# A change to a kernel

A Trainium2 kernel in raw Bass. Each change is traced through the code before it is run; then its result is given, and at the end why.

## The inputs

The reference program's inputs, by name, type and shape:

~~~text
x: float32 [8, 512, 2048]
itok_B_3_7: int32 [8]
L0_cond_weight: float32 [8, 2048, 2048]
L0_ffn_W_res: float32 [16, 2048]
L0_ffn_W_pre: float32 [4, 2048]
L0_ffn_W_post: float32 [4, 2048]
L0_ffn_H_res_base: float32 [4, 4]
L0_ffn_H_pre_base: float32 [4]
L0_ffn_H_post_base: float32 [4]
L0_ffn_gate: float32 [1]
L0_ffn_W_branch: float32 [512, 512]
~~~

## The kernel

This version passes the check below. Parts that the changes do not touch are left out, as marked.

~~~python
from contextlib import ExitStack
import numpy as np
import concourse.bass as bass
from concourse import mybir
F32 = mybir.dt.float32
F32R = mybir.dt.float32r
I32 = mybir.dt.int32
ACT = mybir.ActivationFunctionType
ALU = mybir.AluOpType
AX = mybir.AxisListType.X
P = 128
BATCHES, TOKENS, DIM = 8, 512, 2048
ADAPTERS = 8
STREAMS = 4
C = DIM // STREAMS
TILES = TOKENS // P
CHUNKS = DIM // P
UNIT_CHUNKS = 2
PASS_UNITS = CHUNKS // UNIT_CHUNKS
UNITS = STREAMS * PASS_UNITS
LO_SLOTS = 4
HI_SLOTS = 4
AHEAD = 2
NRES = STREAMS * STREAMS
NLOGIT = NRES + 2 * STREAMS
GATE = NLOGIT
MIX_PAIRS = TILES * 2
OUT_SLOTS = 4
RMS_EPS = 1.1920929e-07
TAU = 0.1
BLOCKS = 2
FAST = 24
FIRST_X = 3
CONSTANTS_AT = 6
WARM_UP = 40
VECTOR_SUBS = (0, 1)
GPSIMD_SUBS = tuple(U for U in range(UNITS) if U not in VECTOR_SUBS)
VS, GS = len(VECTOR_SUBS), len(GPSIMD_SUBS)
TURN_AT = {True: (0, 1, 2, 3), False: (1, 5, 8, 11)}
PROJECT_AT = {True: (1, 2, 3, 4), False: (4, 8, 11, 15)}
SPLIT_AT = {True: (0, 0, 1, 1), False: (1, 3, 4, 6)}
GATHER_AT = 5
RMS_AT = 0
STATS_AT = 3
BLOCK_AT = (3, 12)
FAST_AT = ((5, 12), (13, 20))
FINAL_AT = 20
PRE_AT = (8, 12, 16, 24)
PRE_T_AT = (10, 14, 23, 26)
PRE_SPLIT_AT = (11, 15, 24, 27)
Y_AT = (13, 17, 25, 28)
MIX_AT = (21, 22, 24, 25, 26, 27, 29, 30)
RESIDUAL_AT = (14, 15, 16, 17, 24, 25, 26, 27)
STORE_AT = (23, 24, 26, 27, 28, 29, 31, 31)
DVE_STEPS = 404 + BLOCKS * FAST * 6
ASKS, DONES = 9, 10
END_VECTOR = (((0, 0), (0, 1)), ((1, 0), (1, 1)), ((2, 0), (2, 1)), ((3, 0),))
END_TENSOR = ((0, 2), (1, 2), (2, 2), (3, 1), (3, 2))
END_GPSIMD_TERMS = TILES * STREAMS - 2
PARTS = 2
W_PARTS = X_PARTS = UNIT_CHUNKS * PARTS
ROWMAX, LOG, SUM, COLMAX, A, B, INV = range(7)
def build(nc, xt, xn, wt, ids, wall, base, wb, out):
    ctx = ExitStack()
    with ctx:
        def sb(name, shape, dt=F32):
            return ctx.enter_context(nc.sbuf_tensor(name, shape, dt))
        def ps(name, shape):
            return ctx.enter_context(nc.psum_tensor(name, shape, F32))
        def sem(name):
            return ctx.enter_context(nc.semaphore(name))
        def raw_and_low(name, shape):
            place = nc.sbuf_base
            raw = sb(name + "_raw", shape)
            assert nc.sbuf_base - place == int(np.prod(shape[1:])) * 4
            return raw, nc.alloc_sbuf_tensor_at(name + "_lo", shape, F32R, offset=place)
        x_hi = sb("x_hi", [P, CHUNKS, TOKENS], F32R)
        x_raw, x_lo = raw_and_low("x", [P, CHUNKS, TOKENS])
        w_raw, w_lo = raw_and_low("w", [P, LO_SLOTS, UNIT_CHUNKS, C])
        w_hi = sb("w_hi", [P, HI_SLOTS, UNIT_CHUNKS, C], F32R)
        cond = sb("cond", [P, 2, STREAMS, TILES, C])
        piece = sb("piece", [P, OUT_SLOTS, 2, C])
        cond_t = sb("cond_t", [P, 2, TOKENS], F32R)
        xpre = sb("xpre", [P, C])
        xpre_t = sb("xpre_t", [P, 2, C], F32R)
# ... lines 86 to 93 left out
        logit = sb("logit", [P, TILES, NLOGIT])
        kern = sb("kern", [P, TILES * NRES])
        work = sb("work", [P, TILES * NRES])
        vec = sb("vec", [P, 7, TILES * STREAMS])
        ssq = sb("ssq", [P, TILES, STREAMS])
        gate = sb("gate", [P, 3])
        end_out = x_raw
        end_c, end_term = cond[:, 1, :, :, :], cond[:, 0, :, :, :]
        end_diagonal = w_raw[:].rearrange("p s k c -> p (s k) c")
        assert BATCHES % 2 == 0 and CHUNKS == TILES * STREAMS and LO_SLOTS * UNIT_CHUNKS >= len(END_TENSOR)
        acc = [ps(f"acc{t}", [P, C]) for t in range(TILES)]
        logit_ps = ps("logit_ps", [P, C])
        turn_ps = ps("turn_ps", [P, C])
        y_ps = [ps(f"y_ps{i}", [P, C]) for i in range(2)]
        end_bank = acc + [y_ps[0]]
        w_in = [sem(f"w_in{i}") for i in range(LO_SLOTS)]
        x_in = [sem(f"x_in{i}") for i in range(PASS_UNITS)]
        base_in, wall_in, wb_in = sem("base_in"), sem("wall_in"), sem("wb_in")
        const_hi, const_ready = sem("const_hi"), sem("const_ready")
        ident_zero, ident_ready = sem("ident_zero"), sem("ident_ready")
        w_hi_ready = sem("w_hi_ready")
        w_lo_vector, w_lo_gpsimd = sem("w_lo_vector"), sem("w_lo_gpsimd")
        x_hi_ready, x_lo_ready = sem("x_hi_ready"), sem("x_lo_ready")
        unit_done = sem("unit_done")
        acc_done = sem("acc_done")
        cond_ready = sem("cond_ready")
        acc_free = sem("acc_free")
        turn_done = sem("turn_done")
        cond_hi_ready, cond_lo_ready = sem("cond_hi_ready"), sem("cond_lo_ready")
        project_done = sem("project_done")
        logit_copied, logit_gathered = sem("logit_copied"), sem("logit_gathered")
        stats_read = sem("stats_read")
        act_ask, act_done = sem("act_ask"), sem("act_done")
        gate_exp, gate_ready = sem("gate_exp"), sem("gate_ready")
        pre_ready, pre_turned = sem("pre_ready"), sem("pre_turned")
        pre_hi_ready, pre_lo_ready = sem("pre_hi_ready"), sem("pre_lo_ready")
        y_ready = sem("y_ready")
        pre_weighed, pre_copied = sem("pre_weighed"), sem("pre_copied")
        y_weighed, base_added = sem("y_weighed"), sem("base_added")
        matrix_ready, diagonal_ready = sem("matrix_ready"), sem("diagonal_ready")
        terms_ready, terms_added = sem("terms_ready"), sem("terms_added")
        summed, summed_copied = sem("summed"), sem("summed_copied")
        step = sem("step")
# ... lines 137 to 139 left out
        block = ctx.enter_context(nc.Block())
        def wait_unit(eng, b, unit):
            n, u = divmod(unit, PASS_UNITS)
            if isinstance(b, int) and b * UNITS + unit < 0:
                return
            if u < PASS_UNITS - 1:
                eng.wait_ge(unit_done, (b * STREAMS + n) * (PASS_UNITS - 1) + u + 1)
            else:
                eng.wait_ge(acc_done, (b * STREAMS + n + 1) * TILES)
        def turned_jobs(plan, n, at):
            return [k for k, when in enumerate(plan[n == 0]) if when == at]
        def batches(eng, body, ending):
            for b in range(BATCHES):
                body(b, b % 2, b > 0)
            ending()
        @block.sync
        def _(sp):
            def index(value):
                return value if isinstance(value, int) else sp.snap(value)
            def adapter_of(b):
                return sp.value_load(ids[0:1, bass.ds(b, 1)], min_val=0, max_val=ADAPTERS - 1)
            def load_weights(adapter, b, unit):
                slot = unit % LO_SLOTS
                place = index(adapter * UNITS + unit % UNITS)
                wait_unit(sp, b, unit - LO_SLOTS)
                sp.dma_start(w_raw[:, slot, :, :],
                             wt[bass.ds(place, 1), :, :]
                             .rearrange("a p (k c) -> (a p) k c", k=UNIT_CHUNKS)
                             ).then_inc(w_in[slot], 16)
            def load_x(b, u, pieces_of=None):
                place = index(b * PASS_UNITS + u)
                if pieces_of is not None:
                    count = index(pieces_of * 2 * 16)
                wait_unit(sp, b - 1, 3 * PASS_UNITS + u)
                if pieces_of is not None:
                    for slot in range(OUT_SLOTS):
                        sp.wait_ge(stored[slot], count)
                sp.dma_start(x_raw[:, 2 * u:2 * u + 2, :],
                             xt[bass.ds(place, 1), :, :]
                             .rearrange("a p (k s) -> (a p) k s", k=UNIT_CHUNKS)
                             ).then_inc(x_in[u], 16)
            def load_last_residual(q):
                wait_unit(sp, BATCHES - 1, 3 * PASS_UNITS + q)
                sp.dma_start(end_out[:, 2 * q:2 * q + 2, :], rows(xn, (BATCHES - 1) * MIX_PAIRS + q)
                             ).then_inc(x_in[q], 16)
            def ending():
                load_last_residual(MIX_PAIRS - 1)
                for q in range(MIX_PAIRS):
                    t, p = divmod(q, 2)
                    streams = [(t, 2 * p), (t, 2 * p + 1)]
                    for n, group in enumerate(END_VECTOR):
                        if group[0] in streams:
                            sp.wait_ge(mixed, 1 + (BATCHES - 1) * MIX_PAIRS + n + 1)
                    for n, stream in enumerate(END_TENSOR):
                        if stream in streams:
                            sp.wait_ge(summed_copied, n + 1)
                    if q == MIX_PAIRS - 1:
                        sp.wait_ge(mixed, 1 + (BATCHES - 1) * MIX_PAIRS + len(END_VECTOR) + 1)
                    elif p == 1:
                        sp.wait_ge(terms_added, (t + 1) * STREAMS)
                    sp.dma_start(rows(out, (BATCHES - 1) * MIX_PAIRS + q),
                                 end_out[:, 2 * q:2 * q + 2, :]).then_inc(stored[q % OUT_SLOTS], 16)
            def rows(t, place):
                return t[bass.ds(place, 1), :, :].rearrange("a p (s c) -> (a p) s c", s=2)
            def body(b, parity, end):
                last = isinstance(b, int) and b == BATCHES - 1
                adapter = adapter_of(b)
                if not end:
                    for u in range(PASS_UNITS):
                        load_x(b, u)
                        if u < AHEAD + 2:
                            load_weights(adapter, b, u)
                        if u == 0:
                            sp.dma_start(base_sb[:], base.to_broadcast([P, NLOGIT + 1])
                                         ).then_inc(base_in, 16)
                    sp.dma_start(wall_raw, wall).then_inc(wall_in, 16)
                    sp.dma_start(wb_raw, wb).then_inc(wb_in, 16)
                else:
                    load_x(b, PASS_UNITS - 1)
                for U in range(UNITS):
                    unit = U + AHEAD + 1
                    if unit < UNITS and (end or U > 0):
                        load_weights(adapter, b, unit)
                    if not last:
                        if unit == UNITS - 1:
                            following = adapter_of(b + 1)
                        if unit >= UNITS:
                            load_weights(following, b, unit)
                    for q in range(MIX_PAIRS):
                        slot, use = q % OUT_SLOTS, q // OUT_SLOTS
                        if end and U == STORE_AT[q]:
                            place = index((b - 1) * MIX_PAIRS + q)
                            sp.wait_ge(mixed, 1 + (b - 1) * MIX_PAIRS + q + 1)
                            sp.dma_start(rows(out, place), piece[:, slot, :, :]
                                         ).then_inc(stored[slot], 16)
                        if end and U == RESIDUAL_AT[q]:
                            place = index((b - 1) * MIX_PAIRS + q)
                            if use > 0:
                                sp.wait_ge(stored[slot], ((b - 1) * 2 + 1) * 16)
                            sp.dma_start(piece[:, slot, :, :], rows(xn, place)
                                         ).then_inc(residual_in[slot], 16)
                    if not last and U > 3 * PASS_UNITS:
                        load_x(b + 1, U - 3 * PASS_UNITS - 1,
                               pieces_of=b if end and U == UNITS - 1 else None)
                    if last and U > 3 * PASS_UNITS:
                        load_last_residual(U - 3 * PASS_UNITS - 1)
            batches(sp, body, ending)
            for slot in range(OUT_SLOTS):
                sp.wait_ge(stored[slot], BATCHES * 2 * 16)
        @block.gpsimd
        def _(pool):
            nc.gpsimd.memset(ident[:], 0.0).then_inc(ident_zero, 1)
            pool.wait_ge(ident_zero, 1)
            nc.gpsimd.affine_select(out=ident[:], in_=ident[:], compare_op=ALU.not_equal,
                                    fill=1.0, base=0, pattern=[[-1, P]],
                                    channel_multiplier=1).then_inc(ident_ready, 1)
            def w_low(b, unit):
                pool.wait_ge(w_hi_ready, b * UNITS + unit + 1)
                lo, hi = unit % LO_SLOTS, unit % HI_SLOTS
                for k in range(UNIT_CHUNKS):
                    for part in range(PARTS):
                        cols = slice(part * C // PARTS, (part + 1) * C // PARTS)
                        nc.gpsimd.tensor_tensor(w_lo[:, lo, k, cols], w_raw[:, lo, k, cols],
                                                w_hi[:, hi, k, cols].bitcast(F32), ALU.subtract
                                                ).then_inc(w_lo_gpsimd, 1)
            def x_low(b, u):
                pool.wait_ge(x_hi_ready, b * PASS_UNITS + u + 1)
                for k in range(2 * u, 2 * u + 2):
                    for part in range(PARTS):
                        cols = slice(part * TOKENS // PARTS, (part + 1) * TOKENS // PARTS)
                        nc.gpsimd.tensor_tensor(x_lo[:, k, cols], x_raw[:, k, cols],
                                                x_hi[:, k, cols].bitcast(F32), ALU.subtract
                                                ).then_inc(x_lo_ready, 1)
            def ending():
                first_tile = (BATCHES - 1) * TILES
                def pre_low(t):
                    pool.wait_ge(pre_hi_ready, first_tile + t + 1)
                    pool.wait_ge(pre_copied, t + 1)
                    nc.gpsimd.tensor_tensor(xpre_t[:, 1, :], xpre[:],
                                            xpre_t[:, 0, :].bitcast(F32), ALU.subtract
                                            ).then_inc(pre_lo_ready, 1)
                def add_y(t):
                    for i in range(STREAMS):
                        plane = t * STREAMS + i
                        pool.wait_ge(x_in[plane // 2], (BATCHES + 1) * 16)
                        pool.wait_ge(y_weighed, plane + 1)
                        nc.gpsimd.tensor_tensor(end_out[:, plane, :], end_out[:, plane, :],
                                                end_term[:, i, t, :], ALU.add
                                                ).then_inc(base_added, 1)
                def mix_stream(t):
                    plane = (t + 1) * STREAMS - 1
                    pool.wait_ge(base_added, plane + 1)
                    for j in range(min(STREAMS, END_GPSIMD_TERMS - t * STREAMS)):
                        pool.wait_ge(terms_ready, t * STREAMS + j + 1)
                        if j > 0:
                            pool.wait_ge(terms_added, t * STREAMS + j)
                        nc.gpsimd.tensor_tensor(end_out[:, plane, :], end_out[:, plane, :],
                                                end_term[:, j, t, :], ALU.add
                                                ).then_inc(terms_added, 1)
                pre_low(0)
                for t in range(TILES):
                    if t + 1 < TILES:
                        pre_low(t + 1)
                    add_y(t)
                for t in range(TILES):
                    mix_stream(t)
            def body(b, parity, end):
                last = isinstance(b, int) and b == BATCHES - 1
                for U in range(UNITS):
                    if U + AHEAD in GPSIMD_SUBS:
                        w_low(b, U + AHEAD)
                    if end and U < 2:
                        x_low(b, PASS_UNITS - 2 + U)
                    if U >= 3 * PASS_UNITS + 2 and not last:
                        x_low(b + 1, U - 3 * PASS_UNITS - 2)
            batches(pool, body, ending)
        @block.scalar
        def _(act):
            nc.scalar.preload_act_table_set("natural_log_exp_and_others")
            def w_high(b, unit):
                act.wait_ge(w_in[unit % LO_SLOTS],
                            (b * (UNITS // LO_SLOTS) + unit // LO_SLOTS + 1) * 16)
                wait_unit(act, b, unit - HI_SLOTS)
                nc.scalar.activation(w_hi[:, unit % HI_SLOTS, :, :],
                                     w_raw[:, unit % LO_SLOTS, :, :], ACT.Copy
                                     ).then_inc(w_hi_ready, 1)
            def x_high(b, u):
                act.wait_ge(x_in[u], (b + 1) * 16)
                ks = slice(2 * u, 2 * u + 2)
                nc.scalar.activation(x_hi[:, ks, :], x_raw[:, ks, :], ACT.Copy
                                     ).then_inc(x_hi_ready, 1)
            def evacuate(b, parity, n, t):
                done = (b * STREAMS + n) * TILES + t + 1
                act.wait_ge(acc_done, done)
                if n == 0 and t == 0 and not (isinstance(b, int) and b == 0):
                    act.wait_ge(stats_read, b)
                if n == 0 and not (isinstance(b, int) and b < 2):
                    act.wait_ge(mixed, 1 + (b - 1) * MIX_PAIRS)
                nc.scalar.activation(cond[:, parity, n, t, :], acc[t][:], ACT.Copy
                                     ).then_inc(cond_ready, 1)
                act.wait_ge(cond_ready, done)
                nc.scalar.activation(acc[t][:], acc[t][:], ACT.Square,
                                     accum_out=ssq[:, t, n:n + 1]).then_inc(acc_free, 1)
            def tile_of_previous_pass(b, parity, n, t):
                if n > 0:
                    evacuate(b, parity, n - 1, t)
                else:
                    evacuate(b - 1, 1 - parity, STREAMS - 1, t)
            def ending():
                b, c = BATCHES, BATCHES - 1
                first_tile, job = c * TILES, (BATCHES * STREAMS - 1) * TILES
                asks, dones = c * ASKS, c * DONES
                def weigh(o, i, weight, signal):
                    nc.scalar.activation(o, i, ACT.Copy, scale=weight).then_inc(signal, 1)
                def split_pre(t):
                    act.wait_ge(pre_turned, first_tile + t + 1)
                    if t > 0:
                        act.wait_ge(y_ready, first_tile + t)
                    nc.scalar.activation(xpre_t[:, 0, :], y_ps[t % 2][:], ACT.Copy
                                         ).then_inc(pre_hi_ready, 1)
                    if t > 0:
                        act.wait_ge(pre_lo_ready, first_tile + t)
                    nc.scalar.activation(xpre[:], y_ps[t % 2][:], ACT.Copy
                                         ).then_inc(pre_copied, 1)
                def weigh_streams(t):
                    for j in range(STREAMS):
                        weigh(end_term[:, j, t, :], end_c[:, j, t, :],
                              logit[:, t, NRES + j:NRES + j + 1], pre_weighed)
                def weigh_y(t):
                    act.wait_ge(y_ready, first_tile + t + 1)
                    for i in range(STREAMS):
                        weigh(end_term[:, i, t, :], acc[t][:],
                              logit[:, t, NRES + STREAMS + i:NRES + STREAMS + i + 1], y_weighed)
                def mix_weight(t, i, j):
                    return kern[:, t * NRES + i * STREAMS + j:][:, 0:1]
                def diagonal(n, j):
                    t, i = END_TENSOR[n]
                    weigh(end_diagonal[:, n, j * P:(j + 1) * P], ident[:],
                          mix_weight(t, i, j), diagonal_ready)
                def term(t, j):
                    if j == 0:
                        act.wait_ge(base_added, (t + 1) * STREAMS)
                    weigh(end_term[:, j, t, :], end_c[:, j, t, :], mix_weight(t, 3, j),
                          terms_ready)
                def copy_sum(n):
                    t, i = END_TENSOR[n]
                    act.wait_ge(summed, n + 1)
                    nc.scalar.activation(end_out[:, t * STREAMS + i, :], end_bank[n][:], ACT.Copy
                                         ).then_inc(summed_copied, 1)
# ... lines 389 to 391 left out
                for k in range(C // P):
                    act.wait_ge(turn_done, job + k + 1)
                    if k == 1:
                        act.wait_ge(y_ready, first_tile)
                    else:
                        act.wait_ge(project_done, job + max(0, k - 1))
                    nc.scalar.activation((cond_t, xpre_t)[k % 2][:, 0, :],
# ... lines 399 to 428 left out
            def split_turned(job):
                act.wait_ge(turn_done, job + 1)
                if not (isinstance(job, int) and job == 0):
                    act.wait_ge(project_done, job)
                nc.scalar.activation(cond_t[:, 0, :], turn_ps[:], ACT.Copy
                                     ).then_inc(cond_hi_ready, 1)
            def answer(asked, o, i, func, scale=1.0):
                act.wait_ge(act_ask, asked)
                nc.scalar.activation(o, i, func, scale=scale).then_inc(act_done, 1)
            def copy_logits(b):
                act.wait_ge(project_done, b * STREAMS * TILES)
                nc.scalar.activation(xpre[0:2 * NLOGIT, :], logit_ps[0:2 * NLOGIT, :],
                                     ACT.Copy).then_inc(logit_copied, 1)
            def answer_rms(asks, dones):
                answer(asks + 1, vec[:, 1, 0:TILES], vec[:, 0, 0:TILES], ACT.Ln)
                act.wait_ge(act_done, dones + 1)
                nc.scalar.activation(vec[:, 2, 0:TILES], vec[:, 1, 0:TILES], ACT.Exp,
                                     scale=-0.5).then_inc(act_done, 1)
            def answer_softmaxes(asks):
                heads = logit[:, :, NRES:NLOGIT]
                answer(asks + 2, heads, heads, ACT.Exp)
            def answer_log_step(asks, k):
                ask = asks + (3 if k == 0 else 6)
                if k > 0:
                    answer(ask, vec[:, LOG, :], vec[:, SUM, :], ACT.Ln)
                    ask = ask + 1
                answer(ask, work[:], work[:], ACT.Exp)
                answer(ask + 1, vec[:, LOG, :], vec[:, SUM, :], ACT.Ln)
                answer(ask + 2, work[:], work[:], ACT.Exp)
            def body(b, parity, end):
                last = isinstance(b, int) and b == BATCHES - 1
                if not end:
                    for u in range(FIRST_X):
                        x_high(b, u)
                        if u < AHEAD:
                            w_high(b, u)
                asks, dones = (b - 1) * ASKS, (b - 1) * DONES
                for U in range(UNITS):
                    n, u = divmod(U, PASS_UNITS)
                    if u == 0 and (n > 0 or end):
                        tile_of_previous_pass(b, parity, n, TILES - 1)
                    if U + AHEAD < UNITS:
                        w_high(b, U + AHEAD)
                    elif not last:
                        w_high(b + 1, U + AHEAD - UNITS)
                    for k in turned_jobs(SPLIT_AT, n, u):
                        if n > 0 or end:
                            split_turned((b * STREAMS + n - 1) * TILES + k)
                    if end and U == RMS_AT:
                        answer_rms(asks, dones)
                    if end and U == STATS_AT - 1:
                        copy_logits(b)
                    if end and U < 2:
                        x_high(b, PASS_UNITS - 2 + U)
                    if not last and U >= 3 * PASS_UNITS + 2:
                        x_high(b + 1, U - 3 * PASS_UNITS - 2)
                    if not end and U + AHEAD in range(FIRST_X, PASS_UNITS):
                        x_high(b, U + AHEAD)
                    if not end and U == CONSTANTS_AT:
                        act.wait_ge(wall_in, 16)
                        nc.scalar.activation(wall_sb[:, :, 0:NLOGIT], wall_raw, ACT.Copy
                                             ).then_inc(const_hi, 1)
                        act.wait_ge(wb_in, 16)
                        nc.scalar.activation(wb_sb[:, 0, :, :], wb_raw, ACT.Copy
                                             ).then_inc(const_hi, 1)
                        act.wait_ge(base_in, 16)
                        nc.scalar.activation(gate[:, 0:1], base_sb[:, GATE:GATE + 1], ACT.Exp,
                                             scale=-1.0).then_inc(gate_exp, 1)
                    if end and U == STATS_AT:
                        answer_softmaxes(asks)
                    if end and U in BLOCK_AT:
                        answer_log_step(asks, BLOCK_AT.index(U))
                    for t in range(TILES):
                        if end and U == PRE_SPLIT_AT[t]:
                            act.wait_ge(pre_turned, (b - 1) * TILES + t + 1)
                            if t > 0:
                                act.wait_ge(y_ready, (b - 1) * TILES + t)
                            nc.scalar.activation(xpre_t[:, 0, :], y_ps[t % 2][:], ACT.Copy
                                                 ).then_inc(pre_hi_ready, 1)
                    if u == PASS_UNITS - 1:
                        for t in range(TILES - 1):
                            evacuate(b, parity, n, t)
            batches(act, body, ending)
        @block.vector
        def _(dve):
            def w_low(b, unit):
                dve.wait_ge(w_hi_ready, b * UNITS + unit + 1)
                lo, hi = unit % LO_SLOTS, unit % HI_SLOTS
                nc.vector.tensor_tensor(w_lo[:, lo, :, :], w_raw[:, lo, :, :],
                                        w_hi[:, hi, :, :].bitcast(F32), ALU.subtract
                                        ).then_inc(w_lo_vector, 1)
            def x_low(b, u):
                dve.wait_ge(x_hi_ready, b * PASS_UNITS + u + 1)
                ks = slice(2 * u, 2 * u + 2)
                nc.vector.tensor_tensor(x_lo[:, ks, :], x_raw[:, ks, :],
                                        x_hi[:, ks, :].bitcast(F32), ALU.subtract
                                        ).then_inc(x_lo_ready, X_PARTS)
            def constants():
                dve.wait_ge(const_hi, 2)
                nc.vector.tensor_tensor(wall_sb[:, :, NLOGIT:2 * NLOGIT], wall_raw,
                                        wall_sb[:, :, 0:NLOGIT].bitcast(F32), ALU.subtract
                                        ).then_inc(const_ready, 1)
                nc.vector.tensor_tensor(wb_sb[:, 1, :, :], wb_raw,
                                        wb_sb[:, 0, :, :].bitcast(F32), ALU.subtract
                                        ).then_inc(const_ready, 1)
                dve.wait_ge(ident_ready, 1)
                nc.vector.tensor_tensor(pair_sum[:], ident[0:2 * NLOGIT, 0:NLOGIT],
                                        ident[0:2 * NLOGIT, NLOGIT:2 * NLOGIT], ALU.add
                                        ).then_inc(const_ready, 1)
                dve.wait_ge(gate_exp, 1)
                nc.vector.tensor_scalar(gate[:, 1:2], gate[:, 0:1], 1.0, None, ALU.add
                                        ).then_inc(gate_ready, 1)
                dve.wait_ge(gate_ready, 1)
                nc.vector.reciprocal(gate[:, 1:2], gate[:, 1:2]).then_inc(gate_ready, 1)
                dve.wait_ge(gate_ready, 2)
                nc.vector.tensor_scalar(gate[:, 2:3], gate[:, 1:2], -1.0, 1.0, ALU.mult,
                                        ALU.add).then_inc(mixed, 1)
                dve.wait_ge(mixed, 1)
            def turned_low(job):
                dve.wait_ge(cond_hi_ready, job + 1)
                nc.vector.tensor_tensor(cond_t[:, 1, :], turn_ps[:],
                                        cond_t[:, 0, :].bitcast(F32), ALU.subtract
                                        ).then_inc(cond_lo_ready, 1)
            def body(b, parity, end, alone=False):
                first = not end
                last = isinstance(b, int) and b == BATCHES - 1
                c = b - 1
                count = [0]
                def mark(ins):
                    ins.then_inc(step, 1)
                    count[0] += 1
                    return count[0]
                def after(number):
                    dve.wait_ge(step, c * DVE_STEPS + number)
                def link(ins):
                    after(mark(ins))
                asked = [0, 0]
                def ask(ins, dones=1):
                    ins.then_inc(act_ask, 1)
                    asked[1] += dones
                    dve.wait_ge(act_done, c * DONES + asked[1])
# ... lines 570 to 579 left out
                def small(k):
                    return vec[:, k, :].rearrange("p (t i) -> p t i", i=STREAMS)
                def over_rows(k):
                    return small(k).unsqueeze(3).to_broadcast([P, TILES, STREAMS, STREAMS])
                def over_columns(k):
                    return small(k).unsqueeze(2).to_broadcast([P, TILES, STREAMS, STREAMS])
                def mean_square():
                    dve.wait_ge(acc_free, b * STREAMS * TILES)
                    link(reduce(vec[:, 0, 0:TILES], ssq[:], AX, ALU.add))
                    nc.vector.tensor_scalar(vec[:, 0, 0:TILES], vec[:, 0, 0:TILES], 1.0 / DIM,
                                            RMS_EPS, ALU.mult, ALU.add).then_inc(act_ask, 1)
                    asked[1] += 2
                def statistics():
                    dve.wait_ge(act_done, c * DONES + asked[1])
                    ms, r0, t = vec[:, 0, 0:TILES], vec[:, 2, 0:TILES], vec[:, 4, 0:TILES]
                    link(tt(t, r0, r0, ALU.mult))
                    link(tt(t, t, ms, ALU.mult))
                    link(nc.vector.tensor_scalar(t, t, -0.5, 1.5, ALU.mult, ALU.add))
                    link(tt(vec[:, 5, 0:TILES], r0, t, ALU.mult))
                    dve.wait_ge(logit_gathered, b)
                    tt(logit[:], turn_ps[:, 0:TILES * NLOGIT].rearrange(
                        "p (t l) -> p t l", l=NLOGIT),
                       vec[:, 5, 0:TILES].unsqueeze(2).to_broadcast([P, TILES, NLOGIT]),
                       ALU.mult).then_inc(stats_read, 1)
                    dve.wait_ge(stats_read, b)
                    link(tt(logit[:], logit[:],
                            base_sb[:, 0:NLOGIT].unsqueeze(1).to_broadcast([P, TILES, NLOGIT]),
                            ALU.add))
                    link(reduce(head, heads, AX, ALU.max))
                    tt(heads, heads, head_b, ALU.subtract).then_inc(act_ask, 1)
                    asked[1] += 1
                    z = logit[:, :, 0:NRES]
                    link(nc.vector.tensor_scalar(z, z, 1.0 / TAU, None, ALU.mult))
                def softmaxes():
                    dve.wait_ge(act_done, c * DONES + asked[1] - 1)
                    link(reduce(head, heads, AX, ALU.add))
                    link(nc.vector.reciprocal(vec[:, A, 0:2 * TILES], vec[:, A, 0:2 * TILES]))
                    link(tt(heads, heads, head_b, ALU.mult))
                def log_step(k):
# ... lines 619 to 626 left out
                    link(reduce(small(ROWMAX), source, AX, ALU.max))
                    tt(work_r, source, over_rows(ROWMAX), ALU.subtract).then_inc(act_ask, 1)
                    asked[1] += 1
                    if k == 0:
# ... lines 631 to 687 left out
                def pre_low(t):
                    dve.wait_ge(pre_hi_ready, c * TILES + t + 1)
                    nc.vector.tensor_tensor(xpre_t[:, 1, :], y_ps[t % 2][:],
                                            xpre_t[:, 0, :].bitcast(F32), ALU.subtract
                                            ).then_inc(pre_lo_ready, 1)
                def mix(t, p):
# ... lines 694 to 697 left out
                    for j in range(STREAMS + 1):
                        for s in range(2):
                            i = 2 * p + s
                            if j < STREAMS:
                                source = cond[:, 1 - parity, j, t, :]
                                weight = kern[:, t * NRES + i * STREAMS + j:][:, 0:1]
                            else:
                                source = y_ps[t % 2][:]
                                weight = logit[:, t, NRES + STREAMS + i:][:, 0:1]
# ... lines 707 to 713 left out
                            if j == STREAMS and s == 1:
                                ins.then_inc(mixed, 1)
                            else:
                                written[s] = mark(ins)
                def share_ending():
                    for k in range(C // P):
# ... lines 720 to 722 left out
                        nc.vector.tensor_tensor(parts[:, 1, :], (turn_ps, y_ps[0])[k % 2][:],
                                                parts[:, 0, :].bitcast(F32), ALU.subtract
                                                ).then_inc(cond_lo_ready, 1)
                        if k == 2:
# ... lines 727 to 732 left out
                    def add_term(t, i, j):
                        plane = end_out[:, t * STREAMS + i, :]
                        return nc.vector.scalar_tensor_tensor(
                            out=plane, in0=end_c[:, j, t, :],
                            scalar=kern[:, t * NRES + i * STREAMS + j:][:, 0:1],
                            in1=plane, op0=ALU.mult, op1=ALU.add)
                    for group in END_VECTOR:
                        dve.wait_ge(base_added, max(t * STREAMS + i for t, i in group) + 1)
                        written = {}
                        for j in range(STREAMS):
                            for stream in group:
# ... lines 744 to 746 left out
                                if j == STREAMS - 1 and stream == group[-1]:
                                    ins.then_inc(mixed, 1)
                                else:
                                    written[stream] = mark(ins)
                    dve.wait_ge(terms_added, END_GPSIMD_TERMS)
                    for k in range(END_GPSIMD_TERMS, TILES * STREAMS):
                        ins = add_term(TILES - 1, STREAMS - 1, k % STREAMS)
                        if k < TILES * STREAMS - 1:
                            link(ins)
                        else:
                            ins.then_inc(mixed, 1)
                if alone:
                    share_ending()
                    return
                if first:
                    for u in range(FIRST_X):
                        x_low(b, u)
                        if u < AHEAD:
                            w_low(b, u)
                for U in range(UNITS):
                    n, u = divmod(U, PASS_UNITS)
                    if U + AHEAD in VECTOR_SUBS:
                        w_low(b, U + AHEAD)
                    if not last and U + AHEAD >= UNITS:
                        w_low(b + 1, U + AHEAD - UNITS)
                    if first and U + AHEAD in range(FIRST_X, PASS_UNITS):
                        x_low(b, U + AHEAD)
                    if first and U == CONSTANTS_AT:
                        constants()
                    for k in turned_jobs(SPLIT_AT, n, u):
                        if n > 0 or end:
                            turned_low((b * STREAMS + n - 1) * TILES + k)
                    if not end:
                        continue
                    if U == RMS_AT:
                        mean_square()
                    if U == STATS_AT:
                        statistics()
                    for t in range(TILES):
                        if U == PRE_SPLIT_AT[t]:
                            pre_low(t)
                    for k in range(BLOCKS):
                        if U == BLOCK_AT[k]:
                            log_step(k)
                        start, stop = FAST_AT[k]
                        if start <= U < stop:
                            fast_steps(FAST * (U + 1 - start) // (stop - start)
                                       - FAST * (U - start) // (stop - start))
                    if U == FINAL_AT:
                        final_matrix()
                    for q in range(MIX_PAIRS):
                        if U == MIX_AT[q]:
                            mix(q // 2, q % 2)
                    for t in range(TILES):
                        if U == PRE_AT[t]:
                            pre(t)
                if end:
                    assert count[0] == DVE_STEPS, count[0]
            batches(dve, body, lambda: body(BATCHES, 0, True, alone=True))
        @block.tensor
        def _(pe):
            def half_unit(b, U, half):
                n, u = divmod(U, PASS_UNITS)
                if half:
                    pass
                elif U in VECTOR_SUBS:
                    pe.wait_ge(w_lo_vector, b * VS + VECTOR_SUBS.index(U) + 1)
                else:
                    pe.wait_ge(w_lo_gpsimd, (b * GS + GPSIMD_SUBS.index(U) + 1) * W_PARTS)
                if n == 0 and not half:
                    pe.wait_ge(x_lo_ready, (b * PASS_UNITS + u + 1) * X_PARTS)
                for t in range(half * TILES // 2, (half + 1) * TILES // 2):
                    if u == 0 and not (n == 0 and isinstance(b, int) and b == 0):
                        pe.wait_ge(acc_free, (b * STREAMS + n - 1) * TILES + t + 1)
                    rows = slice(t * P, (t + 1) * P)
                    for k in range(UNIT_CHUNKS):
                        chunk = UNIT_CHUNKS * u + k
                        wh, wl = w_hi[:, U % HI_SLOTS, k, :], w_lo[:, U % LO_SLOTS, k, :]
                        xh, xl = x_hi[:, chunk, rows], x_lo[:, chunk, rows]
                        for m, (stationary, moving) in enumerate(((xh, wh), (xh, wl), (xl, wh))):
                            mm = nc.tensor.matmul(acc[t][:], stationary, moving,
                                                  start=(chunk == 0 and m == 0),
                                                  stop=(chunk == CHUNKS - 1 and m == 2))
                    if u == PASS_UNITS - 1:
                        mm.then_inc(acc_done, 1)
                if half and u < PASS_UNITS - 1:
                    mm.then_inc(unit_done, 1)
            def turn(source, plane_job, k):
                if k == 0:
                    pe.wait_ge(cond_ready, plane_job + TILES)
                if not (isinstance(plane_job, int) and plane_job + k == 0):
                    pe.wait_ge(cond_lo_ready, plane_job + k)
                for t in range(TILES):
                    mm = nc.tensor.transpose(turn_ps[:, t * P:(t + 1) * P],
                                             source[:, t, k * P:(k + 1) * P], ident[:])
                mm.then_inc(turn_done, 1)
            def project(n, k, job, parts=cond_t):
                pe.wait_ge(cond_lo_ready, job + 1)
                chunk = n * (C // P) + k
                nc.tensor.matmul(logit_ps[0:2 * NLOGIT, :], wall_sb[:, chunk, :],
                                 parts[:, 0, :], start=(chunk == 0), stop=False,
                                 skip_group_check=True)
                mm = nc.tensor.matmul(logit_ps[0:NLOGIT, :], wall_sb[:, chunk, 0:NLOGIT],
                                      parts[:, 1, :], start=False, stop=(chunk == CHUNKS - 1),
                                      skip_group_check=True)
                mm.then_inc(project_done, 1)
            def gather(b):
                pe.wait_ge(logit_copied, b)
                for t in range(TILES):
                    mm = nc.tensor.matmul(turn_ps[:, t * NLOGIT:(t + 1) * NLOGIT],
                                          xpre[0:2 * NLOGIT, t * P:(t + 1) * P], pair_sum[:],
                                          start=True, stop=True)
                mm.then_inc(logit_gathered, 1)
            def turn_pre(c, t):
                tile = c * TILES + t
                pe.wait_ge(pre_ready, tile + 1)
                pe.wait_ge(mixed, 1 + c * MIX_PAIRS + max(0, t - 1) * 2)
                for k in range(C // P):
                    cols = slice(k * P, (k + 1) * P)
                    mm = nc.tensor.transpose(y_ps[t % 2][:, cols], xpre[:, cols], ident[:])
                mm.then_inc(pre_turned, 1)
            def branch(c, t, bank):
                pe.wait_ge(pre_lo_ready, c * TILES + t + 1)
                for k in range(C // P):
                    cols = slice(k * P, (k + 1) * P)
                    high, low = xpre_t[:, 0, cols], xpre_t[:, 1, cols]
                    for m, (stationary, half) in enumerate(((high, 0), (high, 1), (low, 0))):
                        mm = nc.tensor.matmul(bank[:], stationary, wb_sb[:, half, k, :],
                                              start=(k == 0 and m == 0),
                                              stop=(k == C // P - 1 and m == 2))
                mm.then_inc(y_ready, 1)
            def ending():
                first_tile, job = (BATCHES - 1) * TILES, (BATCHES * STREAMS - 1) * TILES
                def turn_last(k):
                    if k == 0:
                        pe.wait_ge(cond_ready, job + TILES - 1)
                    if k == 1:
                        pe.wait_ge(mixed, 1 + (BATCHES - 1) * MIX_PAIRS)
                    else:
                        pe.wait_ge(cond_lo_ready, job + max(0, k - 1))
                    for t in range(TILES):
                        if k == 0 and t == TILES - 1:
                            pe.wait_ge(cond_ready, job + TILES)
                        mm = nc.tensor.transpose((turn_ps, y_ps[0])[k % 2][:, t * P:(t + 1) * P],
                                                 end_c[:, STREAMS - 1, t, k * P:(k + 1) * P],
                                                 ident[:])
                    mm.then_inc(turn_done, 1)
                def turn_terms(t):
                    pe.wait_ge(pre_weighed, (t + 1) * STREAMS)
                    if t > 1:
                        pe.wait_ge(pre_copied, t - 1)
                    for k in range(C // P):
                        cols = slice(k * P, (k + 1) * P)
                        for j in range(STREAMS):
                            mm = nc.tensor.matmul(y_ps[t % 2][:, cols], end_term[:, j, t, cols],
                                                  ident[:], start=(j == 0),
                                                  stop=(j == STREAMS - 1))
                    mm.then_inc(pre_turned, 1)
                turn_last(0)
                for k in range(C // P):
                    if k + 1 < C // P:
                        turn_last(k + 1)
                    project(STREAMS - 1, k, job + k, (cond_t, xpre_t)[k % 2])
                gather(BATCHES)
                pe.wait_ge(acc_free, BATCHES * STREAMS * TILES)
                turn_terms(0)
                for t in range(TILES):
                    if t + 1 < TILES:
                        turn_terms(t + 1)
                    branch(BATCHES - 1, t, acc[t])
                for n, (t, i) in enumerate(END_TENSOR):
                    pe.wait_ge(base_added, (t + 1) * STREAMS)
                    nc.tensor.matmul(end_bank[n][:], ident[:], end_out[:, t * STREAMS + i, :],
                                     start=True, stop=False)
                for n, (t, i) in enumerate(END_TENSOR):
                    for j in range(STREAMS):
                        pe.wait_ge(diagonal_ready, n * STREAMS + j + 1)
                        mm = nc.tensor.matmul(end_bank[n][:],
                                              end_diagonal[:, n, j * P:(j + 1) * P],
                                              end_c[:, j, t, :], start=False,
                                              stop=(j == STREAMS - 1))
                    mm.then_inc(summed, 1)
            def body(b, parity, end):
                for H in range(2 * UNITS):
                    U, half = divmod(H, 2)
                    n = U // PASS_UNITS
                    half_unit(b, U, half)
                    if n > 0 or end:
                        job = (b * STREAMS + n - 1) * TILES
                        plane, side = (n - 1, parity) if n > 0 else (STREAMS - 1, 1 - parity)
                        at = H % (2 * PASS_UNITS)
                        for k in turned_jobs(PROJECT_AT, n, at):
                            project(plane, k, job + k)
                        for k in turned_jobs(TURN_AT, n, at):
                            if n == 1 and k == 0 and not end:
                                pe.wait_ge(const_ready, 3)
                            if n == 1 and k == 0 and end:
                                pe.wait_ge(stats_read, b)
                            turn(cond[:, side, plane, :, :], job, k)
                    if end and H == GATHER_AT:
                        gather(b)
                    for t in range(TILES):
                        if end and half and U == PRE_T_AT[t]:
                            turn_pre(b - 1, t)
                        if end and half and U == Y_AT[t]:
                            branch(b - 1, t, y_ps[t % 2])
            pe.wait_ge(ident_ready, 1)
            for _ in range(WARM_UP):
                nc.tensor.transpose(turn_ps[:, 0:P], ident[:], ident[:])
            batches(pe, body, ending)
def kernel(x, itok_B_3_7, L0_cond_weight, L0_ffn_W_res, L0_ffn_W_pre, L0_ffn_W_post,
# ... lines 958 to 980 left out
    args = [nc.dram_tensor(name, a.shape, mybir.dt.from_np(a.dtype), kind="ExternalInput").ap()
            for name, a in arrays.items()]
    out = nc.dram_tensor("out", (BATCHES * MIX_PAIRS, P, 2 * C), F32, kind="ExternalOutput").ap()
# ... lines 984 to 988 left out
~~~

## The check

Each version is built for the chip and then run in the instruction-level simulator with its race detector on. The run must end, and the outputs must be finite and agree with the reference within bounds. A version can fail by a data race, a semaphore race, a deadlock, NaN or inf, wrong values, a read of memory that it has not written, or a refusal by the build. The simulator fills memory that was never written with NaN and refuses most reads of bytes that still belong to an earlier tile. The race detector takes semaphore waits and drains, with what follows from them, as order. Queue order serves between TensorE's matmuls and transposes, except in the row-tile case below; on another engine it does not order a compute instruction's write after an earlier compute instruction's read, whatever the distance. It also counts as data races, when nothing orders them, two engines on one PSUM bank and 32-partition quadrant, reads included; two matmuls from different row tiles of one tiling mode into one bank and quadrant; and two Pool instructions in which different Q7 cores both read or both write the same 16 partitions, the cores being counted from each operand's start partition. A wait on an engine's compute instruction covers its earlier compute instructions. Most reads of SBUF or PSUM bytes last written under another tensor's name are refused, padding included.

## Change 1, to the kernel above

~~~diff
--- before.py
+++ after.py
@@ -33,9 +33,6 @@
 FIRST_X = 3
 CONSTANTS_AT = 6
 WARM_UP = 40
-VECTOR_SUBS = (0, 1)
-GPSIMD_SUBS = tuple(U for U in range(UNITS) if U not in VECTOR_SUBS)
-VS, GS = len(VECTOR_SUBS), len(GPSIMD_SUBS)
 TURN_AT = {True: (0, 1, 2, 3), False: (1, 5, 8, 11)}
 PROJECT_AT = {True: (1, 2, 3, 4), False: (4, 8, 11, 15)}
 SPLIT_AT = {True: (0, 0, 1, 1), False: (1, 3, 4, 6)}
@@ -57,8 +54,6 @@
 END_VECTOR = (((0, 0), (0, 1)), ((1, 0), (1, 1)), ((2, 0), (2, 1)), ((3, 0),))
 END_TENSOR = ((0, 2), (1, 2), (2, 2), (3, 1), (3, 2))
 END_GPSIMD_TERMS = TILES * STREAMS - 2
-PARTS = 2
-W_PARTS = X_PARTS = UNIT_CHUNKS * PARTS
 ROWMAX, LOG, SUM, COLMAX, A, B, INV = range(7)
 def build(nc, xt, xn, wt, ids, wall, base, wb, out):
     ctx = ExitStack()
@@ -112,7 +107,7 @@
         const_hi, const_ready = sem("const_hi"), sem("const_ready")
         ident_zero, ident_ready = sem("ident_zero"), sem("ident_ready")
         w_hi_ready = sem("w_hi_ready")
-        w_lo_vector, w_lo_gpsimd = sem("w_lo_vector"), sem("w_lo_gpsimd")
+        w_lo_ready = sem("w_lo_ready")
         x_hi_ready, x_lo_ready = sem("x_hi_ready"), sem("x_lo_ready")
         unit_done = sem("unit_done")
         acc_done = sem("acc_done")
@@ -253,23 +248,6 @@
             nc.gpsimd.affine_select(out=ident[:], in_=ident[:], compare_op=ALU.not_equal,
                                     fill=1.0, base=0, pattern=[[-1, P]],
                                     channel_multiplier=1).then_inc(ident_ready, 1)
-            def w_low(b, unit):
-                pool.wait_ge(w_hi_ready, b * UNITS + unit + 1)
-                lo, hi = unit % LO_SLOTS, unit % HI_SLOTS
-                for k in range(UNIT_CHUNKS):
-                    for part in range(PARTS):
-                        cols = slice(part * C // PARTS, (part + 1) * C // PARTS)
-                        nc.gpsimd.tensor_tensor(w_lo[:, lo, k, cols], w_raw[:, lo, k, cols],
-                                                w_hi[:, hi, k, cols].bitcast(F32), ALU.subtract
-                                                ).then_inc(w_lo_gpsimd, 1)
-            def x_low(b, u):
-                pool.wait_ge(x_hi_ready, b * PASS_UNITS + u + 1)
-                for k in range(2 * u, 2 * u + 2):
-                    for part in range(PARTS):
-                        cols = slice(part * TOKENS // PARTS, (part + 1) * TOKENS // PARTS)
-                        nc.gpsimd.tensor_tensor(x_lo[:, k, cols], x_raw[:, k, cols],
-                                                x_hi[:, k, cols].bitcast(F32), ALU.subtract
-                                                ).then_inc(x_lo_ready, 1)
             def ending():
                 first_tile = (BATCHES - 1) * TILES
                 def pre_low(t):
@@ -303,16 +281,7 @@
                     add_y(t)
                 for t in range(TILES):
                     mix_stream(t)
-            def body(b, parity, end):
-                last = isinstance(b, int) and b == BATCHES - 1
-                for U in range(UNITS):
-                    if U + AHEAD in GPSIMD_SUBS:
-                        w_low(b, U + AHEAD)
-                    if end and U < 2:
-                        x_low(b, PASS_UNITS - 2 + U)
-                    if U >= 3 * PASS_UNITS + 2 and not last:
-                        x_low(b + 1, U - 3 * PASS_UNITS - 2)
-            batches(pool, body, ending)
+            ending()
         @block.scalar
         def _(act):
             nc.scalar.preload_act_table_set("natural_log_exp_and_others")
@@ -516,13 +485,13 @@
                 lo, hi = unit % LO_SLOTS, unit % HI_SLOTS
                 nc.vector.tensor_tensor(w_lo[:, lo, :, :], w_raw[:, lo, :, :],
                                         w_hi[:, hi, :, :].bitcast(F32), ALU.subtract
-                                        ).then_inc(w_lo_vector, 1)
+                                        ).then_inc(w_lo_ready, 1)
             def x_low(b, u):
                 dve.wait_ge(x_hi_ready, b * PASS_UNITS + u + 1)
                 ks = slice(2 * u, 2 * u + 2)
                 nc.vector.tensor_tensor(x_lo[:, ks, :], x_raw[:, ks, :],
                                         x_hi[:, ks, :].bitcast(F32), ALU.subtract
-                                        ).then_inc(x_lo_ready, X_PARTS)
+                                        ).then_inc(x_lo_ready, 1)
             def constants():
                 dve.wait_ge(const_hi, 2)
                 nc.vector.tensor_tensor(wall_sb[:, :, NLOGIT:2 * NLOGIT], wall_raw,
@@ -765,7 +734,7 @@
                             w_low(b, u)
                 for U in range(UNITS):
                     n, u = divmod(U, PASS_UNITS)
-                    if U + AHEAD in VECTOR_SUBS:
+                    if U + AHEAD < UNITS:
                         w_low(b, U + AHEAD)
                     if not last and U + AHEAD >= UNITS:
                         w_low(b + 1, U + AHEAD - UNITS)
@@ -776,6 +745,10 @@
                     for k in turned_jobs(SPLIT_AT, n, u):
                         if n > 0 or end:
                             turned_low((b * STREAMS + n - 1) * TILES + k)
+                    if end and U < 2:
+                        x_low(b, PASS_UNITS - 2 + U)
+                    if not last and U >= 3 * PASS_UNITS + 2:
+                        x_low(b + 1, U - 3 * PASS_UNITS - 2)
                     if not end:
                         continue
                     if U == RMS_AT:
@@ -807,14 +780,10 @@
         def _(pe):
             def half_unit(b, U, half):
                 n, u = divmod(U, PASS_UNITS)
-                if half:
-                    pass
-                elif U in VECTOR_SUBS:
-                    pe.wait_ge(w_lo_vector, b * VS + VECTOR_SUBS.index(U) + 1)
-                else:
-                    pe.wait_ge(w_lo_gpsimd, (b * GS + GPSIMD_SUBS.index(U) + 1) * W_PARTS)
+                if not half:
+                    pe.wait_ge(w_lo_ready, b * UNITS + U + 1)
                 if n == 0 and not half:
-                    pe.wait_ge(x_lo_ready, (b * PASS_UNITS + u + 1) * X_PARTS)
+                    pe.wait_ge(x_lo_ready, b * PASS_UNITS + u + 1)
                 for t in range(half * TILES // 2, (half + 1) * TILES // 2):
                     if u == 0 and not (n == 0 and isinstance(b, int) and b == 0):
                         pe.wait_ge(acc_free, (b * STREAMS + n - 1) * TILES + t + 1)
~~~

### Trace

1. Hunks in diff order.
 - `VECTOR_SUBS`, `GPSIMD_SUBS`, `VS`, `GS` go; `PARTS`, `W_PARTS`, `X_PARTS` go.
 - `w_lo_vector` and `w_lo_gpsimd` become one semaphore, `w_lo_ready`.
 - The gpsimd block loses `w_low`, `x_low` and `body`; only `ending()` runs after the identity is built.
 - Vector `w_low` increments `w_lo_ready` by 1; vector `x_low` increments `x_lo_ready` by 1 rather than 4.
 - The vector body runs `w_low(b, U + AHEAD)` for every U + 2 < 32, and gains two `x_low` calls, after the `turned_low` jobs and before `if not end: continue`.
 - `half_unit` on the tensor engine waits on `w_lo_ready` and on the unscaled `x_lo_ready`.
 - Buffers concerned: `w_raw`/`w_lo` (same bytes), `w_hi`, `x_raw`/`x_lo` (same bytes), `x_hi`. No PSUM bank and no allocation size changes.

2. Removed names. Printed uses of `VECTOR_SUBS`, `GPSIMD_SUBS`, `VS`, `GS`, `W_PARTS` and `X_PARTS` are all inside the altered hunks. Lines are left out of log_step, mix, pre, ending, share_ending and others; whether they use a removed name cannot be read.

3. Counts of `w_lo_ready`. Batch 0 runs `w_low(0,0)` and `w_low(0,1)` before the loop, then units 2..31 at U = 0..29. At U = 30 and 31 come `w_low(1,0)` and `w_low(1,1)`. Unit U of batch b is therefore increment number b*32 + U + 1, and `pe.wait_ge(w_lo_ready, b * UNITS + U + 1)` asks for exactly that. One engine makes all the increments, so no other increment can fill a count. The counts agree.

4. Counts of `x_lo_ready`. Batch 0: u = 0..2 before the loop, u = 3..7 at U = 1..5, giving 8. At U = 26..31 come `x_low(1,0)`..`x_low(1,5)`, giving 14; u = 6 and 7 of batch 1 follow at U = 0 and 1 of batch 1. The wait `b * PASS_UNITS + u + 1` matches that order.

5. Could a buffer be overwritten while Vector reads it? `w_high` of unit + 4 waits `wait_unit(act, b, unit - HI_SLOTS)`, and the tensor engine reaches that only after `w_lo_ready` for the old unit, which is after Vector's read of `w_hi` and write of `w_lo`. `load_weights` waits the same unit before refilling `w_raw`. `load_x` waits unit 24 + u of the previous batch, behind `x_lo_ready`. These chains of waits close the question.

6. Is the subtraction legal on Vector? Inputs and output are SBUF tensors starting at partition 0, the same quadrant, and the batch 0 calls already have this form. The lone pool `ending()` first waits `pre_hi_ready` for 29 and `pre_copied` for 1, then `x_in` and `y_weighed`; the removed pool body supplied none of these. Nothing opens here.

7. Vector is now a supplier of every unit, so each wait it makes needs a look. Batch 0, U = 6: `constants()` waits `const_hi` 2, which ScalarE gives at its own U = 6, after `w_high(0,8)`; that needs unit 4 done, and `w_low(0,4)` ran at U = 2. Middle trip, U = 12: `turned_low` of job 2 needs the turn at at = 8, which is unit 12 half 0, and `w_low(0,12)` ran at U = 10. U = 26: `x_low(1,0)` waits `x_hi_ready` 9; `x_high(1,0)` needs the load issued after unit 24, and units through 28 have their low parts. U = 31: `x_low(1,5)` needs unit 29. Batch 0 gets through.

8. Batch 1, U = 0 on Vector, in code order: `w_low(1,2)`; `turned_low(12)` and `turned_low(13)`; then the new `if end and U < 2: x_low(b, PASS_UNITS - 2 + U)`, that is `x_low(1,6)`; only afterwards `if U == RMS_AT: mean_square()` with `RMS_AT = 0`. `x_low(1,6)` waits `x_hi_ready` >= 1*8 + 6 + 1 = 15.

9. Who gives the fifteenth `x_hi_ready`? ScalarE has made 3 + 5 + 6 = 14 by the end of batch 0. The next is `x_high(1,6)` at its U = 0. Its order there is: `tile_of_previous_pass`, `w_high(1,2)`, `split_turned(12)` and `(13)`, then `if end and U == RMS_AT: answer_rms(asks, dones)`, and after that `if end and U < 2: x_high(b, PASS_UNITS - 2 + U)`. Can `answer_rms` pass without Vector? With asks = 0 it does `act.wait_ge(act_ask, 1)`.

10. Who increments `act_ask`? Vector alone in the printed code, through `ask`, `mean_square`, `statistics` and `log_step`. In batch 0 `if not end: continue` skips all of them, so `act_ask` is 0. The first increment is the `tensor_scalar` of `mean_square()` in batch 1, behind `x_low(1,6)` in Vector's program. The cycle is: Vector waits for `x_hi_ready` 15; ScalarE must first pass `act_ask` 1; that increment stands after Vector's wait. Each engine runs its own stream in order, and the Trainium skill's PSUM page calls the ScalarE and VectorE queues strict FIFO, so neither can step past. Formerly the pool engine made the `x_low(1,6)` wait, leaving Vector free to ask.

11. Could a left-out line break the cycle? The omitted scalar lines are inside `ending`, reached only after all bodies, and the omitted vector helpers are called at U >= 3 or in `ending`. The decisive order at U = 0 is fully printed.

12. Remaining place: the tensor engine would go on to unit 6, wait `x_lo_ready` 15 and stop too. SP then stalls on `wait_unit`.

13. Weighing: buffer order and counts close, and no earlier race appears in batch 0. The circular wait at batch 1, U = 0 between `x_low(1,6)` and `answer_rms` holds on every schedule. The forecast is a deadlock.

Verdict before the run: it deadlocks (chance of passing: 2 in 100).

### Result

The version deadlocked.

~~~text
DeadlockException: Deadlock detected!
simulate(): machine quiescent with 32 timeline(s) still parked — deadlock:
  core 0 I-18387: parked on SemWait { wait: SyncWait { sync_type: semaphore, id: 129, ant_name: Some("cond_lo_ready"), wait_mode: sem_ge_imm, wait_value: Some(15), wait_reg: None }, receive_overhead_ns: 29 }
  core 0 I-25843: parked on SemWait { wait: SyncWait { sync_type: semaphore, id: 123, ant_name: Some("unit_done"), wait_mode: sem_ge_imm, wait_value: Some(31), wait_reg: None }, receive_overhead_ns: 0 }
  core 0 I-2697: parked on SemWait { wait: SyncWait { sync_type: semaphore, id: 140, ant_name: Some("pre_hi_ready"), wait_mode: sem_ge_imm, wait_value: Some(29), wait_reg: None }, receive_overhead_ns: 8 }
  core 0 I-3042: parked on SemWait { wait: SyncWait { sync_type: semaphore, id: 134, ant_name: Some("act_ask"), wait_mode: sem_ge_imm, wait_value: Some(1), wait_reg: None }, receive_overhead_ns: 8 }
[cut]
~~~

## Trying a fix

Steps 8 to 10 found this fault: the parked `act_ask` wait for 1 is the `answer_rms` wait. Tensor's `cond_lo_ready` 15 and SP's `unit_done` 31 are followers. A repair must ask before `x_low(1, 6)`; moving `mean_square()` up leaves ScalarE's order alone.

~~~diff
--- before.py
+++ after.py
@@ -746,4 +746,6 @@
                         if n > 0 or end:
                             turned_low((b * STREAMS + n - 1) * TILES + k)
+                    if end and U == RMS_AT:
+                        mean_square()
                     if end and U < 2:
                         x_low(b, PASS_UNITS - 2 + U)
@@ -752,6 +754,4 @@
                     if not end:
                         continue
-                    if U == RMS_AT:
-                        mean_square()
                     if U == STATS_AT:
                         statistics()
~~~

`mean_square()` needs only `acc_free` 16, which ScalarE gives before `answer_rms`, so the ask comes out and `x_high(1, 6)` follows. At U = 1 both engines split jobs 14 and 15 before the x work, and no asks stand at U >= 26. The order of the `step` marks and asks is unchanged. The remaining risk is a fault in a later batch or in the ending that the deadlock hid. Chance of passing: 90 in 100.

The patched version passed the check.

The run confirms that asking before `x_low(1, 6)` lets all batches and the ending through with no race reported; the patched version was not run on a chip. The patch cures the fault: only the place of `mean_square()` changes, and every subtraction that the change moved stays on Vector. It adds no order beyond need, as ScalarE already places `x_high` behind `answer_rms`. The try's sentence that a repair must ask before `x_low(1, 6)` is too strong: another place to mend, untried, is ScalarE, with `x_high` before `answer_rms`.

## Why change 1 failed

An engine that stands at a wait issues nothing that comes later in its own program, so an increment behind that wait cannot help to satisfy it. Here that follows from the printed program order; the Trainium skill's PSUM page agrees, calling the ScalarE and VectorE queues strict FIFO. Before the change Pool made this wait, which left Vector free to ask. A chip would hang too (not run).

The trace in hindsight. Steps 8 to 10 decided it.

Step 12 is false: "go on to unit 6, wait `x_lo_ready` 15". Vector's last low part is `w_low(1,2)`, number 35, so unit 3 (number 36) is already out of reach. The tensor engine stops earlier still, after the second half of unit 1, at `project` with k = 2, which wants `cond_lo_ready` 12 + 2 + 1 = 15. The SP stall named there is real: it is the load of unit 6 waiting for unit 2, 28 + 2 + 1 = 31.

Step 11 is too wide: `reduce`, whose definition is not printed, is called by `mean_square()` at U = 0. It stands after the blocked `x_low`, so the forecast is not touched.

The result settles that batch 0 gets through, as step 7 traced, and that no race came first. Step 2 left names in unseen lines open; the build went through, and the patched version ran to its end with every moved call in place.

To carry over. When work with its wait moves from one engine's queue to another's, list what the new queue must still issue after that wait, and check that neither the awaited engine nor any engine that it waits for needs any of it before the awaited increment.
